# A change to a kernel

A Trainium2 kernel in raw Bass. Each change is traced through the code before it is run; then its result is given, and at the end why.

## The inputs

From the reference program:

~~~python
kernel_name = 'mk_macaron_d2_jaxref_r8_f7df9a'
~~~

The reference program's inputs, by name, type and shape:

~~~text
L0_attn_x: float32 [2, 1024, 256]
L0_attn_ln1_g: float32 [256]
L0_attn_ln1_b: float32 [256]
L0_attn_ln2_g: float32 [256]
L0_attn_ln2_b: float32 [256]
L0_attn_tm_decay: float32 [256]
L0_attn_tm_first: float32 [256]
L0_attn_tm_mk: float32 [1, 1, 256]
L0_attn_tm_mv: float32 [1, 1, 256]
L0_attn_tm_mr: float32 [1, 1, 256]
L0_attn_Wk: float32 [256, 256]
L0_attn_Wv: float32 [256, 256]
L0_attn_Wr: float32 [256, 256]
L0_attn_Wo: float32 [256, 256]
L0_attn_cm_mk: float32 [1, 1, 256]
L0_attn_cm_mr: float32 [1, 1, 256]
L0_attn_Wkey: float32 [1024, 256]
L0_attn_Wval: float32 [256, 1024]
L0_attn_Wcr: float32 [256, 256]
L0_ffn_gate_w: float32 [256, 8]
L0_ffn_w_gate: float32 [8, 256, 176]
L0_ffn_w_up: float32 [8, 256, 176]
L0_ffn_w_down: float32 [8, 176, 256]
L0_ffn_sw_gate: float32 [256, 352]
L0_ffn_sw_up: float32 [256, 352]
L0_ffn_sw_down: float32 [352, 256]
L1_attn_W_in: float32 [768, 256]
L1_attn_b_in: float32 [768]
L1_attn_W_out: float32 [256, 256]
L1_attn_b_out: float32 [256]
L1_ffn_gate_w: float32 [256, 32]
L1_ffn_wg: float32 [32, 256, 96]
L1_ffn_wu: float32 [32, 256, 96]
L1_ffn_wd: float32 [32, 96, 256]
L1_ffn_sg: float32 [256, 192]
L1_ffn_su: float32 [256, 192]
L1_ffn_sd: float32 [192, 256]
~~~

## The kernel

This version passes the check below. Parts that the changes do not touch are left out, as marked.

~~~python
import math
from contextlib import ExitStack
import concourse.bass as bass
from concourse import mybir
F32 = mybir.dt.float32
F32R = mybir.dt.float32r
I32 = mybir.dt.int32
ACT = mybir.ActivationFunctionType
ALU = mybir.AluOpType
AX = mybir.AxisListType
P = 128
D = 256
# ... lines 13 to 16 left out
NB = NTOK // BT
# ... lines 18 to 28 left out
class Layer:
    def __init__(self, experts, top, width, parts):
        self.E, self.K, self.H, self.parts = experts, top, width, parts
# ... lines 32 to 34 left out
        self.TILES = (NTOK * top + experts * (P - 1)) // P
        self.PAIRS = -(-self.TILES // 2)
        self.ROWS = 2 * self.PAIRS * P
        self.NG = NT * top
        self.early = [min(self.PAIRS, (top * (t + 1) + experts) // 2) for t in range(TT)]
    def tiles_in(self, i):
        return min(2, self.TILES - 2 * i)
LY = [Layer(8, 2, 176, 2), Layer(32, 6, 96, 1)]
LAYER = [LY[0], LY[0], LY[1], LY[1]]
PAIR0 = [0, LY[0].PAIRS, 2 * LY[0].PAIRS, 2 * LY[0].PAIRS + LY[1].PAIRS]
GATHER0 = [0, NB * LY[0].NG, 2 * NB * LY[0].NG, 2 * NB * LY[0].NG + NB * LY[1].NG]
# ... lines 46 to 89 left out
def program(nc, x_in, w0s, w0e, wsq, wa0, w1, wsh1, win, wout, gate0, gate1, vecs, rope, bcol, brow, ident_in, tri_in, cvec_in, xd, yd, out):
# ... lines 91 to 107 left out
    with ExitStack() as ctx:
# ... lines 109 to 253 left out
        YB, A_BANK, B_BANK = 0, 4, 6
# ... lines 255 to 298 left out
        scattered = [sem(f"scattered{f}") for f in range(4)]
# ... lines 300 to 406 left out
        def _(sp):
# ... lines 408 to 428 left out
            def tiles(f, between=None):
# ... lines 430 to 436 left out
                sp.wait_ge(scattered[f], 16 * NB * ly.NG)
# ... lines 438 to 487 left out
        def _(pool):
# ... lines 489 to 506 left out
            def scatter_tile(f, t):
# ... lines 508 to 514 left out
                for k in range(ly.K):
                    nc.gpsimd.indirect_dma_start(xd[f // 2][:, :], bass.IndirectOffsetOnAxis(ap=slot_of[:, t, k:k + 1], axis=0),
                                                 xnt[:, t, :], None).then_inc(scattered[f], 16)
# ... lines 518 to 1463 left out
        def _(dve):
# ... lines 1465 to 1635 left out
            def experts(f, bank):
                dve.wait_ge(RT.erow, f + 1)
                if f == 3:
                    copy(emap2[0:1, 0:2 * LAYER[f].PAIRS], ps[0:1, bank, P:P + 2 * LAYER[f].PAIRS])
                copy(emap[0:1, 0:2 * LAYER[f].PAIRS], ps[0:1, bank, 0:2 * LAYER[f].PAIRS]).then_inc(RT.emap, 1)
# ... lines 1641 to 1652 left out
                for i in range(2):
                    st.do(nc.vector.tensor_reduce(wt[:, tiles_of(b), k + i], eq[i][:, :, 0:E], AX.X, ALU.add))
                st.sync()
                if k + 2 == K:
                    stt(wt[:, tiles_of(b), 0:K], wt[:, tiles_of(b), 0:K], 0.5, tot[:, 1, tiles_of(b)].unsqueeze(2).broadcast_to([P, NT, K]),
                        ALU.mult, ALU.mult).then_inc(RT.wt, 1)
            def prod(ch):
                if ch.kind == "c":
                    return
                dve.wait_ge(CK.silu, ch.i + 1)
                rows = S_of[ch.kind][0:ch.H, ch.i % 2, :]
                tt(rows, rows, ps[0:ch.H, ch.bank + 1, :], ALU.mult).then_inc(CK.prod, 1)
            def low_hidden(ch):
                dve.wait_ge(CK.hi, ch.i + 1)
                hl = HL_of[ch.kind]
                tt(hl[0:ch.H, 1, ch.i % 2, :], S_of[ch.kind][0:ch.H, ch.i % 2, :], hl[0:ch.H, 0, ch.i % 2, :].bitcast(F32), ALU.subtract).then_inc(CK.lo, 1)
            def finish(ch):
                rows = XT[:, tiles_of(ch.b), :].rearrange("p a d -> p (a d)")
                sums = ps[:, YB:YB + 2, :].rearrange("p a n -> p (a n)")
                dve.wait_ge(CK.down, ch.i + 1)
                if ch.kind == "c":
                    gate = SR[:, ch.b % 2].rearrange("p a d -> p (a d)")
                    dve.wait_ge(A0.sr, ch.b + 1)
                    dve.wait_ge(A0.xx, ch.b + 1)
                    st.do(stt(gate, gate, 1.0, sums, ALU.add, ALU.mult))
                    st.sync()
                    stt(rows, gate, 0.5, rows, ALU.mult, ALU.add).then_inc(CK.sum, 1)
                else:
                    stt(rows, sums, 0.5, rows, ALU.mult, ALU.add).then_inc(CK.sum, 1)
            def shared(f, b):
                chunks = RUN["s", f, b][0]
                for i, ch in enumerate(chunks):
                    prod(ch)
                    if i:
                        low_hidden(chunks[i - 1])
                low_hidden(chunks[-1])
                finish(chunks[-1])
            def gathered(f, m):
                t, k, n = gather_of(f, m)
                if m % LAYER[f].NG == 0:
                    dve.wait_ge(RT.wt, NB * f + t // NT + 1)
                    dve.wait_ge(CK.sum, GROUP["s", f, t // NT] + 1)
                dve.wait_ge(g_landed[n % G_RING], 16 * (n // G_RING + 1))
                if k > 0:
                    dve.wait_ge(g_used, n)
                stt(XT[:, t, :], G[:, n % G_RING, :], wt[:, t, k:k + 1], XT[:, t, :], ALU.mult, ALU.add).then_inc(g_used, 1)
            def gathered_all(f, first=0, end=None):
                for m in range(first, NB * LAYER[f].NG if end is None else end):
                    gathered(f, m)
            def tiles(f, per_pair, after, beside=None, ahead=None, between=None):
                ly = LAYER[f]
                q0, q1 = PAIR0[f], PAIR0[f] + ly.PAIRS
                lag = 1 if f < 2 else 2
                done = [0]
                def gated(q):
                    dve.wait_ge(TL.silu, q + 1)
                    m = ly.tiles_in(q - q0)
                    bank = up_bank(f, q)
                    if f < 2:
                        src = ps[:, bank:bank + m, ly.H:2 * ly.H]
                    else:
                        src = ps[:, bank, 0:2 * m * ly.H].rearrange("p (a u h) -> p a u h", a=m, u=2)[:, :, 1, :]
                    tt(hid[:, q % 2, 0:m, 0:ly.H], hid[:, q % 2, 0:m, 0:ly.H], src, ALU.mult).then_inc(TL.hid, 1)
                def rows(q):
                    dve.wait_ge(TL.down, q + 1)
                    if q >= Y_RING:
                        dve.wait_ge(TL.sent[q % Y_RING], 16 * (q // Y_RING))
                    m = ly.tiles_in(q - q0)
                    copy(yo[:, q % Y_RING, 0:m].rearrange("p a d -> p (a d)"), ps[:, down_bank(f, q), 0:m * D]).then_inc(TL.y, 1)
                def h_low3(q):
                    dve.wait_ge(TL.hT, q + 1)
                    if q >= 2:
                        dve.wait_ge(TL.down, q - 1)
                    n = ly.tiles_in(q - q0) * P
                    part = lambda v: hTp[0:ly.part, q % 2, v].rearrange("p a t -> p (a t)")[:, 0:n]
                    tt(part(1), ps[0:ly.part, 2, 0:n], part(0).bitcast(F32), ALU.subtract).then_inc(TL.hlo, 1)
                for q in range(q0, q1):
                    if ahead:
                        ahead(q - q0)
                    gated(q)
# ... lines 1733 to 1738 stand in the diff
                        rows(q - lag)
                    if f < 2 and q - q0 < NB:
                        weights(f, q - q0)
                    rounds = ly.K // 2
                    if f >= 2 and 2 <= q - q0 < 2 + NB * rounds:
                        n = q - q0 - 2
                        weight_pair(f, n // rounds, 2 * (n % rounds))
                    for _ in range(per_pair):
                        m = done[0]
                        if m < NB * ly.NG and q - q0 >= ly.early[m // ly.K] + after:
                            gathered(f, m)
                            done[0] += 1
                    if beside:
                        beside(q - q0)
                if f == 3:
                    h_low3(q1 - 1)
                else:
                    for q in range(q1 - lag, q1):
                        rows(q)
                return done[0]
            def first_prepare():
                chunks = [ch for b in range(NB) for ch in RUN["s", 0, b][0]]
                def first_stats(b):
                    dve.wait_ge(x_landed[b], 16)
                    stats(F_NORM[0], b, XT[:, tiles_of(b), :])
                def split_low(b):
                    dve.wait_ge(x_split, b + 1)
                    dve.wait_ge(RT.logits, b + 1)
                    tt(XH[0, b][:, 1], XP[b][:, :, :], XH[0, b][:, 0].bitcast(F32), ALU.subtract).then_inc(F_NORM[0].lo, 1)
                def chunk(k):
                    prod(chunks[k])
                    low_hidden(chunks[k - 1])
                    if k >= 2 and chunks[k - 2].last:
                        finish(chunks[k - 2])
                first_stats(0)
                offsets(F_NORM[0], 0)
                first_stats(1)
                offsets(F_NORM[0], 1)
                first_stats(2)
                zed(0, 0, A_BANK)
                offsets(F_NORM[0], 2)
                chosen(0, 0)
                first_stats(3)
                zed(0, 1, A_BANK)
                split_low(0)
                slots(0, 0, A_BANK + 1)
                offsets(F_NORM[0], 3)
                chosen(0, 1)
                zed(0, 2, A_BANK)
                prod(chunks[0])
                slots(0, 1, A_BANK + 1)
                low_hidden(chunks[0])
                split_low(1)
                chosen(0, 2)
                zed(0, 3, A_BANK)
                prod(chunks[1])
                slots(0, 2, A_BANK + 1)
                chunk(2)
                chosen(0, 3)
                chunk(3)
                slots(0, 3, A_BANK + 1)
                for k in range(4, len(chunks)):
                    chunk(k)
                    if k == 4:
                        split_low(2)
                    if k == 7:
                        split_low(3)
                        experts(0, A_BANK)
                low_hidden(chunks[-1])
                for ch in chunks[-2:]:
                    if ch.last:
                        finish(ch)
            def route_stats(b):
                dve.wait_ge(g_used, GATHER0[1] + (b + 1) * LY[0].NG)
                stats(F_NORM[2], b, XT[:, tiles_of(b), :])
            def route_slots(b):
                slots(2, b, ROUTE)
            def route_low(b):
                dve.wait_ge(x_split, NB + b + 1)
                tt(XH[2, b][:, 1], X2[b][:, :, :], XH[2, b][:, 0].bitcast(F32), ALU.subtract).then_inc(F_NORM[2].lo, 1)
# ... lines 1819 to 1829 left out
            def prepare2(first):
                NG = LY[0].NG
                assert first == 3 * NG
# ... lines 1833 to 1836 left out
                gathered_all(1, first + 4, 4 * NG - 2)
                route_slots(2)
                gathered_all(1, 4 * NG - 2)
# ... lines 1840 to 1855 left out
                experts(2, A_BANK)
# ... lines 1857 to 1888 left out
            def lead_in(i):
                if i == 11:
                    dve.wait_ge(g_used, GATHER0[0] + LY[0].NG)
# ... lines 1892 to 1897 left out
                if i == 17:
                    dve.wait_ge(g_used, GATHER0[0] + 2 * LY[0].NG)
# ... lines 1900 to 1912 left out
            def mixing():
# ... lines 1914 to 1995 left out
                experts(1, A_BANK)
# ... lines 1997 to 2038 left out
                tt(XH[3, b][:, 1], ps[:, B_BANK:B_BANK + 2, :], XH[3, b][:, 0].bitcast(F32), ALU.subtract).then_inc(F_NORM[3].lo, 1)
            def normed(b):
                stats(AT_NORM, b, XT[:, tiles_of(b), :])
                offsets(AT_NORM, b, b >= 2)
            def first_turns(i):
                NG = LY[1].NG
                if i in (35, 47, 59):
                    b = (i - 35) // 12
                    dve.wait_ge(g_used, GATHER0[2] + (b + 1) * NG)
                    stats(AT_NORM, b, XT[:, tiles_of(b), :])
                if i in (39, 51, 63):
                    offsets(AT_NORM, (i - 39) // 12)
                if i == 53:
                    dve.wait_ge(att_in, 16 * 6)
                    residual(0)
                if i == 57:
                    residual(1)
            def down_low(g):
                dve.wait_ge(ew_hi, PARTS0 + g + 1)
                if g == 0:
                    dve.wait_ge(TL.down, PAIR0[3])
                rows = lambda v: v[:, 8 * g:8 * g + 8, :]
                tt(rows(WDL), rows(WDR), rows(WDH).bitcast(F32), ALU.subtract).then_inc(ew_lo, 1)
            def window(first):
                f = 3
                NG = LY[1].NG
                m = [first]
                def gathers(n):
                    for _ in range(n):
                        gathered(2, m[0])
                        m[0] += 1
                rotated(0, "k1", KB[:, 0, 0, :], A1.krot)
                gathers(4)
                rotated(0, "q1", QT[:, 0, 0, :], A1.qrot)
                key_sums(0)
                gathers(4)
                rotated(1, "k1", KB[:, 1, 0, :], A1.krot)
                gathers(4 * NG - m[0])
                rotated(1, "q1", QT[:, 1, 0, :], A1.qrot)
                key_sums(1)
                weighted()
                dve.wait_ge(g_used, GATHER0[2] + 4 * NG)
                stats(AT_NORM, 3, XT[:, tiles_of(3), :])
                offsets(AT_NORM, 3, True)
                added(0, 0)
                added(0, 1)
                dve.wait_ge(A1.add, 2)
                stats(F_NORM[f], 0, XT[:, tiles_of(0), :])
                offsets(F_NORM[f], 0, True)
                added(0, 2)
                added(0, 3)
                dve.wait_ge(A1.add, 4)
                stats(F_NORM[f], 1, XT[:, tiles_of(1), :])
                offsets(F_NORM[f], 1, True)
                rotated(2, "k1", KB[:, 0, 0, :], A1.krot)
                split_low(0)
                chosen(f, 0)
                rotated(2, "q1", QT[:, 0, 0, :], A1.qrot)
                slots(f, 0, A_BANK)
                split_low(1)
                key_sums(2)
                chosen(f, 1)
                residual(2)
                slots(f, 1, A_BANK)
                rotated(3, "k1", KB[:, 1, 0, :], A1.krot)
                residual(3)
                rotated(3, "q1", QT[:, 1, 0, :], A1.qrot)
                key_sums(3)
                weighted()
                for h in range(ST // 2):
                    added(1, h)
                    if h % 2:
                        b = 2 + h // 2
                        dve.wait_ge(A1.add, 5 + h)
                        stats(F_NORM[f], b, XT[:, tiles_of(b), :])
                offsets(F_NORM[f], 2, True)
                offsets(F_NORM[f], 3, True)
                for b in (2, 3):
                    split_low(b)
                    chosen(f, b)
# ... lines 2119 to 2127 stand in the diff
            nc.vector.memset(sc[:, :, 8:16], -1.0)
            nc.vector.memset(sc[:, :, 32:40], -1.0)
            nc.vector.memset(half_page[:, :].bitcast(F32), 63.5 / P)
            nc.vector.memset(one[:, :].bitcast(F32), 1.0)
            dve.wait_ge(raw_in, 48)
            raw0 = rest[:, 0, 0:KD * 8].rearrange("p (k e) -> p k e", k=KD)
            raw1 = val[:, 0:2, :]
            st.do(copy(graw[0][:, :, :], raw0))
            st.do(copy(graw[1][:, :, :], raw1))
            st.sync()
            for l in range(2):
                st.do(copy(gsplit[l][:, 0], graw[l][:, :, :]))
            st.sync()
            for l in range(2):
                st.do(tt(gsplit[l][:, 1], graw[l][:, :, :], gsplit[l][:, 0].bitcast(F32), ALU.subtract))
            copy(tri[:, :], val[:, 2:6, :].rearrange("p a e -> p (a e)")).then_inc(consts_ready, 1)
            dve.wait_ge(consts_in, 48)
            first_prepare()
            lead_out(tiles(0, 2, 3, lead_in))
            dve.wait_ge(g_used, GATHER0[1])
            mixing()
            m = tiles(1, 2, 3, route_beside, route_ahead, route_between)
            prepare2(m)
            m = tiles(2, 2, 5, first_turns)
            window(m)
            m = tiles(3, 2, 5)
            gathered_all(3, m)
def by_k(w):
    return w.reshape(KD, P, -1).transpose(1, 0, 2).reshape(P, -1)
def padded(w, axis, n):
    import numpy as np
    widths = [(0, 0)] * w.ndim
    widths[axis] = (0, n - w.shape[axis])
    return np.pad(w, widths)
def expert_table(gate, up, down, ly):
    import numpy as np
    E, H = ly.E, ly.H
    gu = np.concatenate([gate, up], axis=2).reshape(E, KD, P, 2 * H).transpose(0, 2, 1, 3).reshape(E, P, KD * 2 * H)
    d = padded(down.reshape(E, ly.parts, ly.part, D).transpose(0, 2, 1, 3).reshape(E, ly.part, ly.parts * D), 1, P)
    return np.concatenate([gu, d], axis=2)
def kernel(**inputs):
    import numpy as np
    import concourse.bacc as bacc
    from concourse.bass_utils import run_bass_kernel_spmd
    a = {k: np.asarray(v) for k, v in inputs.items()}
    g = lambda n: a["L0_attn_" + n]
    f0 = lambda n: a["L0_ffn_" + n]
    f1 = lambda n: a["L1_ffn_" + n]
    n = SH0 * P
    sg, su, sd = padded(f0("sw_gate"), 1, n), padded(f0("sw_up"), 1, n), padded(f0("sw_down"), 0, n)
    cut = lambda c: slice(c * P, (c + 1) * P)
    w0s = np.ascontiguousarray(np.stack([np.concatenate([by_k(sg[:, cut(c)]), by_k(su[:, cut(c)]), sd[cut(c)]], axis=1) for c in range(SH0)]))
    w0e = np.ascontiguousarray(expert_table(f0("w_gate"), f0("w_up"), f0("w_down"), LY[0]).transpose(1, 0, 2))
    routed = expert_table(f1("wg"), f1("wu"), f1("wd"), LY[1])
    E1, EW1 = LY[1].E, LY[1].EW
    w1 = np.ascontiguousarray(routed.reshape(E1 // 4, 4, P, EW1).transpose(0, 2, 1, 3).reshape(E1 // 4, P, 4 * EW1))
    half = lambda w, c: by_k(w[:, c * H1:(c + 1) * H1])
    wsh1 = np.ascontiguousarray(np.stack([
        np.concatenate([half(f1("sg"), c), half(f1("su"), c), padded(f1("sd")[c * H1:(c + 1) * H1], 0, P)], axis=1) for c in range(SH1)]))
    wsq = np.ascontiguousarray(np.concatenate([by_k(g(n).T) for n in ("Wk", "Wv", "Wr", "Wo", "Wcr")], axis=1))
    wa0 = np.ascontiguousarray(np.stack([np.concatenate([by_k(g("Wkey").T[:, cut(j)]), g("Wval").T[cut(j)]], axis=1) for j in range(HID)]))
    pair = np.arange(P) ^ 1
    first, second = np.arange(P), P + np.arange(P)
    sel = np.concatenate([D + first, D + pair, D + second, first, pair, second, 2 * D + first, 2 * D + second])
    win = np.ascontiguousarray(a["L1_attn_W_in"][sel].T.reshape(KD, P, 4 * D).transpose(1, 0, 2))
    wout = np.ascontiguousarray(a["L1_attn_W_out"].T.reshape(KD, P, D).transpose(1, 0, 2))
    bcol = np.ascontiguousarray(a["L1_attn_b_in"][sel].reshape(8, P).T)
    brow = np.ascontiguousarray(np.broadcast_to(a["L1_attn_b_out"], (P, D)))
    flat = lambda v: v.reshape(-1, P).T
    vecs = np.ascontiguousarray(np.concatenate([flat(g(n)) for n in VEC], axis=1))
    half = D // 2
    inv = (np.float32(1.0) / np.float32(10000.0) ** (np.arange(0, half, 2, dtype=np.float32) / np.float32(half))).astype(np.float32)
    freq = np.repeat(np.arange(SEQ, dtype=np.float32)[:, None] * inv[None, :], 2, axis=1)
    sign = np.where(np.arange(P) % 2 == 0, -1.0, 1.0).astype(np.float32)[None, :]
    tables = np.stack([np.cos(freq), np.sin(freq) * sign]).astype(np.float32)
    rope = np.ascontiguousarray(tables.transpose(0, 2, 1))
    cvec = np.ascontiguousarray(np.stack([np.arange(P), np.ones(P)], axis=1).astype(np.float32))
    gate = lambda w: np.ascontiguousarray(by_k(w))
    arrays = {
        "x_in": np.ascontiguousarray(a["L0_attn_x"].reshape(NTOK, D)), "w0s": w0s, "w0e": w0e, "wsq": wsq, "wa0": wa0, "w1": w1, "wsh1": wsh1,
# ... lines 2208 to 2218 left out
~~~

## The check

Each version is built for the chip and then run in the instruction-level simulator with its race detector on. The run must end, and the outputs must be finite and agree with the reference within bounds. A version can fail by a data race, a semaphore race, a deadlock, NaN or inf, wrong values, a read of memory that it has not written, or a refusal by the build. The simulator fills memory that was never written with NaN and refuses most reads of bytes that still belong to an earlier tile. The race detector takes semaphore waits and drains, with what follows from them, as order. Queue order serves between TensorE's matmuls and transposes, except in the row-tile case below; on another engine it does not order a compute instruction's write after an earlier compute instruction's read, whatever the distance. It also counts as data races, when nothing orders them, two engines on one PSUM bank and 32-partition quadrant, reads included; two matmuls from different row tiles of one tiling mode into one bank and quadrant; and two Pool instructions in which different Q7 cores both read or both write the same 16 partitions, the cores being counted from each operand's start partition. A wait on an engine's compute instruction covers its earlier compute instructions. Most reads of SBUF or PSUM bytes last written under another tensor's name are refused, padding included.

## Change 1, to the kernel above

~~~diff
--- before.py
+++ after.py
@@ -1733,6 +1733,8 @@
                     if between:
                         between(q - q0)
                     if f == 3:
+                        if q - q0 < 2:
+                            down_low(2 + q - q0)
                         if q > q0:
                             h_low3(q - 1)
                     elif q >= q0 + lag:
@@ -2119,9 +2121,10 @@
                     slots(f, b, A_BANK)
                 for b in range(NB):
                     shared(f, b)
-                    if b == NB - 1:
-                        experts(f, A_BANK)
-                    down_low(b)
+                experts(f, A_BANK)
+                dve.wait_ge(scattered[f], 16 * NB * NG)
+                down_low(0)
+                down_low(1)
             nc.vector.memset(minus_half[:, :], -0.5)
             nc.vector.memset(zeros[:, :], 0.0)
             nc.vector.memset(idle[:, :], 0.0)
~~~

### Trace

1. Hunk 1, in `tiles`, for f == 3 only: at q - q0 = 0 and 1 it issues `down_low(2)` and `down_low(3)`, after `gated(q)` and before any `h_low3(q - 1)`. It touches WDR, WDH, WDL slices 16:24 and 24:32, `ew_hi` and `ew_lo`. Hunk 2, in `window`: the four interleaved `down_low(b)` calls go. `experts(f, A_BANK)` follows the four `shared` calls, then comes a new DVE wait on `scattered[3]`, then `down_low(0)` and `down_low(1)`.

2. Names and shapes. `down_low` is defined in the same enclosing function and is called only when `tiles(3, 2, 5)` runs, so the closure resolves. In `window`, f = 3 and NG = LY[1].NG. The slices 8g:8g+8 for g = 0..3 cover 32 entries, matching LY[1].E = 32. The operands are the same three as before, on the same engine, so no new legality question arises.

3. Can the new wait be met? `scatter_tile` issues ly.K = 6 DMAs per tile, each with `.then_inc(scattered[f], 16)`. There are NB*NT tiles, so the total is 16 * NB * NT * 6 = 16 * NB * NG, exactly the awaited number. It equals SP's `sp.wait_ge(scattered[f], 16 * NB * ly.NG)`. Since it is the full total, every increment must have arrived, so no partial mix of DMA completions can satisfy it. The Trainium skill's DMA page warns about intermediate counts of a shared semaphore; this is not one.

4. Does Pool's scatter need something that DVE issues after the wait? The slots come from `slots(f, b, ...)` for b = 0..3, all earlier in `window`; offsets and `chosen` are earlier too. `experts` also stands before the wait, so `RT.emap` is not held back. Only `down_low` and the tile loop stand behind it. SP's wait shows scatters must finish before SP proceeds past that point for layer 3. Nothing printed makes a scatter depend on `ew_lo`.

5. `experts` itself: formerly at b = 3 after `shared(3, 3)` and before `down_low(3)`. It still follows `shared(3, 3)`. Its `RT.erow` wait stands inside the function. No wait was removed from it.

6. Order of the `down_low` counts. The DVE sequence is still g = 0, 1, 2, 3, with waits `ew_hi` >= PARTS0 + 1 through PARTS0 + 4, and four increments of `ew_lo` in one engine's order. The `TL.down >= PAIR0[3]` wait remains at g = 0, ahead of every WDL write, so layer-2 down work is still finished before the overwrite.

7. Could a layer-3 down matmul read WDL slices 16:32 too early? Run DVE by hand. q0: `gated(q0)`, `down_low(2)`. q0+1: `gated(q0+1)`, `down_low(3)`, `h_low3(q0)`, which increments `TL.hlo`. q0+2: `gated`, then `h_low3(q0+1)`. On the last trip q1-1, `h_low3(q1-2)`, then `h_low3(q1-1)` after the loop. The low hidden part of pair q0 therefore appears only after all four `down_low` calls. A down matmul consuming that part must wait for it, and a wait on a DVE instruction covers its earlier ones. A direct `ew_lo` wait would be met as well. The TensorE lines are left out.

8. Could this placement form a cycle? `gated(q0)` waits `TL.silu >= q0+1`, and `gated(q0+1)` one more. Before the change all `ew_lo` increments preceded them. Now a TensorE wait for the full `ew_lo` total ahead of up(q0) or up(q0+1) would hang. But even without the change, down(q0) needs `h_low3(q0)`, which DVE issues only after `gated(q0+1)`; so up(q0+1) must already precede down(q0) on TensorE. A wait at the first down is satisfiable. Where that wait stands is not printed, so this remains an open risk.

9. Neighbours on DVE. `down_low(2)` sits between `gated(q0)`, writing `hid`, and the gather loop, which writes XT; no listed buffer overlaps by name. `down_low` touches no PSUM, so bank 2 of `h_low3` and the up banks see no new access. WDR and WDH are now read during the first two pairs; any later rewriting of them is not printed.

10. Weighing: the scatter count is exact, its prerequisites are upstream, and WDL completion precedes the first `TL.hlo` increment. The riskiest new access is the write of WDL 24:32 at q0+1, closed by `h_low3(q - 1)` following it. The residual risk is a hang from an early `ew_lo` wait. The forecast is that the version passes.

Verdict before the run: it passes the check (chance of passing: 75 in 100).

### Result

The version passed the check. It also gave the right result on a Trainium2 chip.

## Why change 1 passed

A near version failed with a semaphore race:

~~~text
SemaphoreRace: DVE (I-23128) waits for semaphore $126 scattered3 >= 1520, which can be met by Pool (I-2329) (incremented it to 16), Pool (I-2332) (incremented it to 32), Pool (I-2335) (incremented it to 48), Pool (I-2338) (incremented it to 64), Pool (I-2341) (incremented it to 80), Pool (I-2344) (incremented it to 96), Pool (I-2347) (incremented it to 112), Pool (I-2350) (incremented it to 128), Pool (I-2353) (incremented it to 144), Pool (I-2356) (incremented it to 160), Pool (I-2359) (incremented it to 176), Pool (I-2362) (incremented it to 192), Pool (I-2365) (incremented it to 208), Pool (I-2368) (incremented it to 224), Pool (I-2371) (incremented it to 240), Pool (I-2374) (incremented  [cut]
~~~

From that version to this one:

~~~diff
--- before.py
+++ after.py
@@ -1734,4 +1734,6 @@
                         between(q - q0)
                     if f == 3:
+                        if q - q0 < 2:
+                            down_low(2 + q - q0)
                         if q > q0:
                             h_low3(q - 1)
@@ -2121,7 +2123,7 @@
                     shared(f, b)
                 experts(f, A_BANK)
-                dve.wait_ge(scattered[f], 16 * (NB * NG - 1))
-                for b in range(NB):
-                    down_low(b)
+                dve.wait_ge(scattered[f], 16 * NB * NG)
+                down_low(0)
+                down_low(1)
             nc.vector.memset(minus_half[:, :], -0.5)
             nc.vector.memset(zeros[:, :], 0.0)
~~~

The easiest place to break was the new DVE wait on `scattered[f]`. `scatter_tile` adds 16 per DMA for `ly.K` DMAs per tile. The message's 1520 equals 16 * (NB * NG - 1), so NB * NG is 96 and the full total is 1536.

The line that keeps it right is `dve.wait_ge(scattered[f], 16 * NB * NG)`: it waits for 1536, so every increment is needed and no choice remains as to which ones meet it. The near version had `16 * (NB * NG - 1)`. Its message says that `scattered3 >= 1520` "can be met by" many Pool DMAs; the printed list is cut. The increment left uncounted is ordered neither after the wait nor after the increments that the wait counts, which is the semaphore race. The Trainium skill's DMA page agrees: an intermediate value does not tell which bytes have landed.

The near diff also moves `down_low(2)` and `down_low(3)` into `tiles`, but the message names only `scattered3`. In the passing order `down_low(3)` still precedes `h_low3(q0)`, since both fall in the second trip and `down_low` stands first. The TensorE lines that use WDL and `ew_lo` are left out.

The trace in hindsight. The forecast was right. Step 3 decided it: the full total, 16 * 96 = 1536, against the near version's 1520.

Step 2 is false in that `down_low` "is called only when `tiles(3, 2, 5)` runs": `window` calls `down_low(0)` and `down_low(1)` before that. Its conclusion, that the closure resolves, is unharmed.

Step 4 is false in "Only `down_low` and the tile loop stand behind it": `gathered_all(3, m)` stands behind the wait as well. The conclusion there is unharmed, since the slots and `experts` come before the wait.

Steps 7 and 8 rested on TensorE lines that are left out; step 7 inferred the consumer's wait and step 8 left an early `ew_lo` wait open. Step 9 left later rewriting of WDR and WDH open. The pass settles these doubts for the simulator: no hang and no race were found. The chip run, which gave the right result, is separate evidence of no hang.

To carry over. When a change adds a wait on a semaphore that many DMAs increment, recount all its increments and check that the awaited value is the full total, or that each increment left uncounted is ordered after the wait or after the counted ones; otherwise a wait one DMA short leaves open which DMA is missing.
